# A change to a kernel

A Trainium2 kernel in raw Bass. Each change is traced through the code before it is run; then its result is given, and at the end why.

## The inputs

The reference program's inputs, by name, type and shape:

~~~text
x: float32 [6250, 160]
src: int32 [100000]
dst: int32 [100000]
edge_attr_10: float32 [100000, 10]
edge_attr_12: float32 [100000, 12]
edge_attr_3: float32 [100000, 3]
edge_attr_4: float32 [100000, 4]
edge_attr_64: float32 [100000, 64]
edge_attr_8: float32 [100000, 8]
node_vec1: float32 [6250, 1]
node_vec1_n2: float32 [6250, 1]
node_vec1_n3: float32 [6250, 1]
L0_gnn_W_sc0: float32 [64, 64]
L0_gnn_W_sc1: float32 [32, 32]
L0_gnn_W_l1_0: float32 [64, 64]
L0_gnn_W_l1_1: float32 [32, 32]
L0_gnn_W_fc1: float32 [12, 100]
L0_gnn_W_fc2: float32 [100, 192]
L0_gnn_W_l2_0: float32 [96, 64]
L0_gnn_W_l2_1: float32 [96, 32]
L1_gnn_Ws_sc_a: float32 [64, 64]
L1_gnn_Wv_sc_a: float32 [32, 32]
L1_gnn_Ws_sc_c: float32 [64, 64]
L1_gnn_Wv_sc_c: float32 [32, 32]
L1_gnn_Ws_l1_a: float32 [64, 64]
L1_gnn_Wv_l1_a: float32 [32, 32]
L1_gnn_Ws_l1_c: float32 [64, 64]
L1_gnn_Wv_l1_c: float32 [32, 32]
L1_gnn_W_fc1: float32 [10, 100]
L1_gnn_W_fc2: float32 [100, 192]
L1_gnn_Ws_l2_a: float32 [96, 96]
L1_gnn_Wv_l2_a: float32 [96, 96]
L1_gnn_Ws_l2_c: float32 [96, 96]
L1_gnn_Wv_l2_c: float32 [96, 96]
L1_gnn_Ws_l3: float32 [96, 64]
L1_gnn_Wv_l3: float32 [96, 32]
L2_gnn_W_skip0: float32 [64, 96]
L2_gnn_W_skip1: float32 [32, 32]
L2_gnn_W_nl0: float32 [64, 64]
L2_gnn_W_nl1: float32 [32, 32]
L2_gnn_W_fc1: float32 [64, 64]
L2_gnn_W_fc2: float32 [64, 224]
L2_gnn_W_out_s: float32 [96, 96]
L2_gnn_W_out_v: float32 [128, 32]
L3_gnn_sc_w0: float32 [64, 64]
L3_gnn_sc_w1: float32 [32, 32]
L3_gnn_lin1_w0: float32 [64, 64]
L3_gnn_lin1_w1: float32 [32, 32]
L3_gnn_fc_w1: float32 [8, 64]
L3_gnn_fc_w2: float32 [64, 192]
L3_gnn_lin2_w0: float32 [96, 64]
L3_gnn_lin2_w1: float32 [96, 32]
L3_gnn_lin3_w: float32 [96, 1]
~~~

## The kernel

This version passes the check below. Parts that the changes do not touch are left out, as marked.

~~~python
from contextlib import ExitStack
import numpy as np
import concourse.bass as bass
from concourse import mybir
F32 = mybir.dt.float32
I32 = mybir.dt.int32
BF16 = mybir.dt.bfloat16
U16 = mybir.dt.uint16
ALU = mybir.AluOpType
ACT = mybir.ActivationFunctionType
N = 6250
E = 100000
D = 160
BN = 123
NB = 51
NPAD = BN * NB
LAST = N - (NB - 1) * BN
EC = 782
EPAD = 128 * EC
NOKEY = NPAD - 1
G = 4
GE = 128 * G
NG = 252
ROWS = EPAD + GE
RA, RB = 36, 72
CHA, CHB = 34, 16
NCHA = EC // CHA
SB0, SB1 = 102, 144
SBU = (1, 1, 1, 1)
NT0 = 49
SLOOP = NT0 * sum(SBU)
assert SB0 + 2 * SLOOP + 2 * SB1 == EC and EC % CHA == 0
BLK, LAG = 4, 10
NEV, SKB = 5, 8
ND, KT = 13, 3
NBK = -(-NB // BLK)
def chunks(c0, n):
    return [(c, min(CHB, c0 + n - c)) for c in range(c0, c0 + n, CHB)]
BCH = [chunks(0, SB0), chunks(SB0 + SLOOP, SB1), chunks(SB0 + 2 * SLOOP + SB1, SB1)]
BL0 = [SB0, SB0 + SLOOP + SB1]
MAGIC = 12582912.0
C_S, C_X = float(np.sin(np.pi / 8)), float(np.cos(np.pi / 8))
R3 = float(np.sqrt(3.0))
LAYERS = [
    dict(t="A", kf=12, c0=0, hid=100, wn=192, vb=96, ch=128, nch=3, scale=float(1 / np.sqrt(12.0)), fn=ACT.Silu),
    dict(t="A", kf=10, c0=12, hid=100, wn=192, vb=96, ch=128, nch=3, scale=1.0, fn=ACT.Silu),
    dict(t="B", kf=64, c0=0, hid=64, wn=224, vb=128, ch=120, nch=4, scale=1.0, fn=ACT.Relu),
    dict(t="A", kf=8, c0=22, hid=64, wn=192, vb=96, ch=128, nch=3, scale=float(1 / np.sqrt(8.0)), fn=ACT.Silu),
]
YC, SRCC, LOCC = 30, 34, 35
SHC, DSTC, LOCB, POSC = 64, 69, 70, 71
_INS = [
# ... lines 53 to 61 left out
def program(nc, A, out):
    ctx = ExitStack()
    with ctx:
        def sb(name, shape, dt=F32):
            return ctx.enter_context(nc.sbuf_tensor(name, shape, dt))
        def sem(name):
            return ctx.enter_context(nc.semaphore(name))
        TA = nc.dram_tensor("TA", (ROWS, RA), F32).ap()
        TB = nc.dram_tensor("TB", (ROWS, RB), F32).ap()
        PB = nc.dram_tensor("PB", (EPAD, RB - 64), F32).ap()
        HT = nc.dram_tensor("HT", (NPAD, D), F32).ap()
        SC = nc.dram_tensor("SC", (NPAD, 192), F32).ap()
        X = sb("X", [BN, NB, D])
        ACC = sb("ACC", [128, NB * 4 * BN])
        WK = sb("WK", [128, 11736])
        NP = WK[:, 8704:11736]
        PS = ctx.enter_context(nc.psum_tensor("PS", [128, 4096], F32))
        ident = sb("ident", [128, 128])
        iota1 = sb("iota1", [128, BN])
        ZZ, Z3 = sb("ZZ", [BN, 2, NB]), sb("Z3", [BN, NB])
        Z1, Z2 = ZZ[:, 0, :], ZZ[:, 1, :]
        SA, SCC = sb("SA", [BN, NB]), sb("SCC", [BN, NB])
        STT = sb("STT", [BN, NB, 6])
        MV = sb("MV", [BN, NB, 2])
        VE, RS, NM = sb("VE", [BN, NB]), sb("RS", [BN, NB]), sb("NM", [BN, NB])
        ANG, KK, SN, CS = sb("ANG", [BN, NB]), sb("KK", [BN, NB]), sb("SN", [BN, NB]), sb("CS", [BN, NB])
        TI = [sb("TIA", [64, 256], I32), sb("TIB", [64, 256], I32)]
        BKO = [sb("BKOA", [128, 256]), sb("BKOB", [128, 256])]
        NIF = sb("NIF", [1, 1])
        NI = [sb("NIA", [1, 1], I32), sb("NIB", [1, 1], I32)]
        FLG = sb("FLG", [1, 1], I32)
        WS = [sb("WS0", [64, 128]), sb("WS1", [128, 128]), sb("WS2", [64, 160]), sb("WS3", [64, 128])]
        KV = [sb("KV0", [96, 192]), sb("KV1", [96, 2, 192]), sb("KV2", [96, 192]), sb("KV3", [96, 192])]
        F1 = [sb(f"F1_{l}", [p["kf"], p["hid"]]) for l, p in enumerate(LAYERS)]
        FB = [sb(f"FB{l}", [6 * p["kf"], p["hid"]], BF16) if l != 2 else None for l, p in enumerate(LAYERS)]
        at3 = {0: (24512, 24662), 1: (24762, 24912), 3: (23860, 25012)}
        FP3, FR = {}, {}
        for l, (a3, ar) in at3.items():
            nf, hid = LAYERS[l]["kf"], LAYERS[l]["hid"]
            FP3[l] = [ACC[0:nf, a3 + i * hid // 2:a3 + (i + 1) * hid // 2].bitcast(BF16) for i in range(3)]
            FR[l] = ACC[0:nf, ar:ar + hid]
        identb = sb("identb", [128, 128], BF16)
        F2 = [sb(f"F2_{l}", [p["hid"], p["wn"]]) for l, p in enumerate(LAYERS)]
        OS = [ACC[0:96, 24000 + o:24000 + o + n] for o, n in ((0, 64), (64, 128), (192, 96), (288, 64))]
        OV = [ACC[0:p, 24352 + o:24352 + o + n] for o, n, p in ((0, 32, 96), (32, 64, 96), (96, 32, 128), (128, 32, 96))]
        OS[1], OV[1] = (t.rearrange("p (a n) -> p a n", a=2) for t in (OS[1], OV[1]))
        WO = [sb(f"WO{l}", [p["ch"], p["nch"], (160, 320, 192, 160)[l]]) for l, p in enumerate(LAYERS)]
        L3W = sb("L3W", [96, 1])
        ZERO = sb("ZERO", [128, 1])
        RSC = sb("RSC", [128, 2])
        def wk(a, n, p=128):
            return WK[0:p, a:a + n]
        keyA, keyB = wk(0, EC).bitcast(I32), wk(EC, EC).bitcast(I32)
        nxt = wk(2 * EC, EC).bitcast(I32)
        rec = wk(3 * EC, EC)
# ... lines 117 to 119 left out
        PX = ACC[:, 0:EC * (RB - 64)].rearrange("p (c f) -> p c f", f=RB - 64)
        zero = wk(8 * EC, G * RB)
        masks = ACC[:, 0:NB * 391].bitcast(BF16).rearrange("p (b c) -> p b c", c=EC)
        tb0 = NB * 391
        kf, bq, cum, pos = (ACC[:, tb0 + i * EC:tb0 + (i + 1) * EC] for i in range(4))
        bb = ACC[:, tb0 + 4 * EC:tb0 + 4 * EC + 391].bitcast(BF16)
        z16 = ACC[:, tb0 + 4 * EC + 391:tb0 + 4 * EC + 782].bitcast(BF16)
        LT, ONE = NP[:, 0:128], NP[:, 128:256]
        CNT, INC, OFF = (NP[:, 256 + i * NB:256 + (i + 1) * NB] for i in range(3))
        CF = NP[:, 410:411]
        GI, CMP, BASF = NP[:, 640:896], NP[0:NB, 896:1152], NP[:, 1152:1408]
        GRP, DD, DDB, NGF = NP[0:NB, 411:412], NP[0:NB, 412:413], NP[0:NB, 1408:1536], NP[0:1, 413:414]
        ICC = NP[0:NB, 414:415]
        at = 0
        def take(n, p=128):
            nonlocal at
            v = WK[0:p, at:at + n]
            at += n
            return v
        TT = [take(G * RB) for _ in range(4)]
        GB = [take(G * D).rearrange("p (t f) -> p t f", t=G) for _ in range(2)]
        ET = [take(GE) for _ in range(2)]
        HH = [take(GE) for _ in range(2)]
        OH = [take(G * BN).rearrange("p (t f) -> p t f", t=G) for _ in range(2)]
        MS = [take(G * 480) for _ in range(2)]
# ... lines 145 to 151 left out
        assert at <= 11736, at
        twf = tw.rearrange("p t c f -> p (t c f)")
        XS = [twf[:, i * 144:(i + 1) * 144].bitcast(BF16).rearrange("p (t f) -> p t f", t=G) for i in range(4)]
        XR = twf[:, 576:624].rearrange("p (t f) -> p t f", t=G)
        SL = [tx.rearrange("p t c f -> p (t c f)")[:, u * RB:(u + 2) * RB] for u in range(4)]
# ... lines 157 to 162 left out
        EVL = [EV0, EV1, EV1, EV1]
        SK = [WK[0:BN, 4480 + i * SKB * 192:4480 + (i + 1) * SKB * 192].rearrange("p (j d) -> p j d", j=SKB) for i in range(2)]
        OUTB = WK[0:BN, 0:NB * D].rearrange("p (j d) -> p j d", j=NB)
        SB = 10
        SK3 = [WK[0:BN, NB * D + i * SB * D:NB * D + (i + 1) * SB * D].rearrange("p (j d) -> p j d", j=SB) for i in range(2)]
        OO = [WK[0:BN, 2432 + i * 192:2624 + i * 192] for i in range(2)]
        SG = [WK[0:BN, 2816 + i * 96:2912 + i * 96] for i in range(2)]
        FP = [WK[0:BN, 3008 + i * 160:3168 + i * 160] for i in range(2)]
        hz = [WK[0:BN, 3328 + i * 320:3648 + i * 320] for i in range(2)]
        RW = [NP[0:96, 1856 + i * 96:1952 + i * 96] for i in range(4)]
        RWT = [NP[0:96, 2368 + i * 96:2464 + i * 96] for i in range(4)]
        RW3s, RW3v = NP[0:96, 2880:2944], NP[0:96, 2944:2976]
        def bank(i, n=512, p=128):
            return PS[0:p, i * 512:i * 512 + n]
        psW = [PS[:, i * 1024:(i + 1) * 1024].rearrange("p (t f) -> p t f", t=G) for i in range(2)]
        psH, psT = bank(4), bank(5)
        psTb = bank(5).bitcast(BF16)
        psA = [bank(6), bank(7)]
        psN = [bank(0), bank(1)]
        psO = [bank(i) for i in (2, 3, 0, 1)]
        psC = [bank(4), bank(5)]
        nT, nR = [bank(4), bank(5)], [bank(6), bank(7)]
        s_key, s_x, s_ld, s_w, s_ws, s_sh = (sem(n) for n in ("s_key", "s_x", "s_ld", "s_w", "s_ws", "s_sh"))
        s_g, s_gm = sem("s_g"), sem("s_gm")
        s_d, s_a, s_p = sem("s_d"), sem("s_a"), sem("s_p")
        s_zf = sem("s_zf")
        s_cn, s_cp, s_pos, s_bk = sem("s_cn"), sem("s_cp"), sem("s_pos"), sem("s_bk")
        s_sq, s_sqd, s_shd = sem("s_sq"), sem("s_sqd"), sem("s_shd")
        s_fl, s_gc, s_gi, s_gd, s_gq, s_rk = (sem(n) for n in ("s_fl", "s_gc", "s_gi", "s_gd", "s_gq", "s_rk"))
        s_nx, s_tb, s_free, s_tab = sem("s_nx"), sem("s_tb"), sem("s_free"), sem("s_tab")
# ... lines 193 to 206 left out
        class Edge:
            def __init__(self, l):
                self.L = [sem(f"e{l}_L{i}") for i in range(4)]
                self.G = [sem(f"e{l}_G{i}") for i in range(2)]
                self.T, self.E, self.F1, self.S, self.F2, self.M, self.A, self.V, self.D, self.N = (
                    sem(f"e{l}_{n}") for n in ("T", "E", "F1", "S", "F2", "M", "A", "V", "D", "N"))
        EG = [Edge(l) for l in range(4)]
        block = ctx.enter_context(nc.Block())
        NKEYS = 2
        loads = []
        def kron(l, a, col, W):
            t = KV[l][:, a, :] if l == 1 else KV[l][:, :]
            for c in range(3):
                loads.append((t[32 * c:32 * c + 32, col + 32 * c:col + 32 * c + 32], W))
        w = A
        loads += [(WS[0][:, 0:64], w["L0_gnn_W_l1_0"]), (WS[0][:, 64:128], w["L0_gnn_W_sc0"])]
        kron(0, 0, 0, w["L0_gnn_W_l1_1"])
        kron(0, 0, 96, w["L0_gnn_W_sc1"])
        for a, s in enumerate("ac"):
            loads += [(WS[1][64 * a:64 * a + 64, 0:64], w[f"L1_gnn_Ws_l1_{s}"]),
                      (WS[1][64 * a:64 * a + 64, 64:128], w[f"L1_gnn_Ws_sc_{s}"])]
            kron(1, a, 0, w[f"L1_gnn_Wv_l1_{s}"])
            kron(1, a, 96, w[f"L1_gnn_Wv_sc_{s}"])
            loads += [(RW[a], w[f"L1_gnn_Ws_l2_{s}"]), (RW[2 + a], w[f"L1_gnn_Wv_l2_{s}"])]
        loads += [(RW3s, w["L1_gnn_Ws_l3"]), (RW3v, w["L1_gnn_Wv_l3"])]
        loads += [(WS[2][:, 0:64], w["L2_gnn_W_nl0"]), (WS[2][:, 64:160], w["L2_gnn_W_skip0"])]
        kron(2, 0, 0, w["L2_gnn_W_nl1"])
        kron(2, 0, 96, w["L2_gnn_W_skip1"])
        loads += [(WS[3][:, 0:64], w["L3_gnn_lin1_w0"]), (WS[3][:, 64:128], w["L3_gnn_sc_w0"])]
        kron(3, 0, 0, w["L3_gnn_lin1_w1"])
        kron(3, 0, 96, w["L3_gnn_sc_w1"])
        for l, n in enumerate(("L0_gnn_W_fc", "L1_gnn_W_fc", "L2_gnn_W_fc", "L3_gnn_fc_w")):
            loads += [(F1[l][:, :], w[n + "1"]), (F2[l][:, :], w[n + "2"])]
        loads += [(OS[0], w["L0_gnn_W_l2_0"]), (OV[0], w["L0_gnn_W_l2_1"]),
                  (OS[2], w["L2_gnn_W_out_s"]), (OV[2], w["L2_gnn_W_out_v"]),
                  (OS[3], w["L3_gnn_lin2_w0"]), (OV[3], w["L3_gnn_lin2_w1"]),
                  (L3W[:, :], w["L3_gnn_lin3_w"])]
        places = []
        for l, p in enumerate(LAYERS):
            ns = 96 if l == 2 else 64
            for a in range(2 if l == 1 else 1):
                o_s = OS[l][:, a, :] if l == 1 else OS[l]
                o_v = OV[l][:, a, :] if l == 1 else OV[l]
                blocks = [(0, 96, a * 160, ns, o_s)]
                blocks += [(96 + c * p["vb"], p["vb"], a * 160 + ns + 32 * c, 32, o_v) for c in range(3)]
                for f0, m, col, nn, src in blocks:
                    for k in range(p["nch"]):
                        x0, x1 = max(f0, k * p["ch"]), min(f0 + m, (k + 1) * p["ch"])
                        if x0 < x1:
                            places.append((WO[l][x0 - k * p["ch"]:x1 - k * p["ch"], k, col:col + nn],
                                           src[x0 - f0:x1 - f0, :]))
        def ended(lo, t):
            j = t - 1 if lo == 2 else t
            return j // BLK if 0 <= j < NB and (j % BLK == BLK - 1 or j == NB - 1) else None
        for l in (0, 1, 3):
            nf = LAYERS[l]["kf"]
            for i, k in enumerate((0, 1, 2, 0, 1, 0)):
                places.append((FB[l][nf * i:nf * (i + 1), :], FP3[l][k]))
        def htile(l, j):
            return slice(j * BN, (j + 1) * BN)
        def stored(ln, j):
            k = j % NEV
            return 16 * sum((2 if x >= 2 else 1) * sum(1 for y in range(j if x == ln else NB) if y % NEV == k)
                            for x in range(ln + 1))
        def all_stored(ln):
            return [16 * sum((2 if x >= 2 else 1) * sum(1 for y in range(NB) if y % NEV == k) for x in range(ln + 1))
                    for k in range(NEV)]
        def store(eng, ln, j):
            ev, sm = EVL[ln][j % NEV], s_hd[j % NEV]
            eng.wait_ge(s_ev, ln * NB + j + 1)
            eng.dma_start(HT[htile(ln, j), :], ev[:, 0:160]).then_inc(sm, 16)
            if ln >= 2:
                k = 192 if ln == 2 else 160
                eng.dma_start(SC[htile(ln, j), 0:k], ev[:, 160:160 + k]).then_inc(sm, 16)
        @block.sync
        def _(eng):
# ... lines 283 to 289 left out
            with nc.allow_non_contiguous_dma(reason="small strided weights"):
                for d, s in loads:
                    eng.dma_start(d, s).then_inc(s_w, 16)
                eng.dma_start(sh, A["e3"].rearrange("(p c) f -> p c f", p=128)).then_inc(s_sh, 16)
# ... lines 294 to 309 left out
            def rows_b(t, c, m, sm):
                st = t[:, 0:m * RB].rearrange("p (c f) -> p c f", f=RB)
                eng.dma_start(st[:, :, 0:64], ev[:, c:c + m, :] if isinstance(c, int) else ev[:, bass.ds(c, m), :])\
                   .then_inc(sm, 16)
                eng.dma_start(st[:, :, 64:RB], pv[:, c:c + m, :] if isinstance(c, int) else pv[:, bass.ds(c, m), :])\
                   .then_inc(sm, 16)
# ... lines 316 to 320 left out
            eng.wait_ge(s_wz, 5)
            for d, o in places:
                eng.dma_start(d, o).then_inc(s_wo, 16)
            def put(j):
                eng.wait_ge(s_xo, NB * 3 + j + 1)
                r = BN if j < NB - 1 else LAST
                eng.dma_start(out[j * BN:j * BN + r, :], X[0:r, j, :]).then_inc(s_out, 16)
            for l, p in enumerate(LAYERS):
                e, b = EG[l], 0 if p["t"] == "A" else 1
                R, T = (RA, TA) if b == 0 else (RB, TB)
# ... lines 331 to 338 left out
                def load(i, u):
                    eng.wait_ge(e.M, i * 4 + (u + 1))
                    eng.wait_ge(e.N, i * 4 + (u + 1))
                    r = eng.value_load(TI[b][32:33, bass.ds(i * 4 + (u + 1), 1)], min_val=0, max_val=EPAD)
                    eng.dma_start(TT[u][:, 0:G * R], T[bass.ds(r, GE), :].rearrange("(p t) f -> p (t f)", t=G))\
                       .then_inc(e.L[u], 16)
                if l < 2:
                    def slot(i, u):
                        if not isinstance(i, int) or l:
                            eng.wait_ge(s_bs[u], i * (16 * SBU[u]) + 16 * SBU[u] * NT0 * l)
                            eng.sem_inc(s_sep, 1)
                        rows_b(SL[u], i * sum(SBU) + (BL0[l] + sum(SBU[:u])), SBU[u], s_bl[u])
# ... lines 351 to 375 left out
                    def skip_rows(q):
                        m = min(SKB, NB - q * SKB)
                        eng.dma_start(SK[q % 2][:, 0:m, :],
                                      SC[q * SKB * BN:(q * SKB + m) * BN, 0:192].rearrange("(j p) d -> p j d", p=BN))\
                           .then_inc(s_sk[0][q % 2], 16)
# ... lines 381 to 404 left out
        def _(eng):
# ... lines 406 to 413 left out
            eng.wait_ge(s_g, 8)
            eng.memset(ident[:, :], 0.0).then_inc(s_g, 1)
            eng.memset(LT, 1.0).then_inc(s_g, 1)
            eng.wait_ge(s_g, 10)
# ... lines 418 to 426 left out
            eng.iota(iota1[:, :], [[1, BN]], base=1, channel_multiplier=0,
                     allow_small_or_imprecise_dtypes=True).then_inc(s_g, 1)
            eng.iota(GI[:, :], [[1, 256]], base=-1, channel_multiplier=0,
                     allow_small_or_imprecise_dtypes=True).then_inc(s_gm, 1)
            k = 0
            def fill(st, sl):
                eng.tensor_copy(st[:, :, SRCC:SRCC + 1].bitcast(I32), keyB[:, sl].unsqueeze(2)).then_inc(s_prep, 1)
                eng.tensor_scalar(st[:, :, LOCC:LOCC + 1], keyA[:, sl].unsqueeze(2), 1.0, None, ALU.add).then_inc(s_prep, 1)
            def place(T, ps, st, sm):
                for q in range(st.shape[1]):
                    eng.indirect_dma_start(out=T[:, :], out_offset=bass.IndirectOffsetOnAxis(ap=ps(q), axis=0),
                                           in_=st[:, q, :], in_offset=None).then_inc(sm, 16)
# ... lines 439 to 500 left out
                def follow(i, u):
                    eng.wait_ge(e.A, i * 4 + (u + 2))
                    eng.sem_inc(s_sep, 1)
                def gather(i, u):
                    idx = TT[u][:, 0:G * R].rearrange("p (t f) -> p t f", t=G)
                    eng.wait_ge(e.L[u], i * 16 + 16)
                    eng.wait_ge(e.M, i * 4 + (u + 3))
                    eng.sem_inc(s_sep, 1)
                    for t in range(G):
                        eng.indirect_dma_start(
                            out=GB[u % 2][:, t, :], out_offset=None, in_=HT[:, :],
                            in_offset=bass.IndirectOffsetOnAxis(ap=idx[:, t, vc:vc + 1].bitcast(I32), axis=0))\
                           .then_inc(e.G[u % 2], 16)
                def scatter(i, u):
                    r = SBU[u]
                    st = SL[u][:, 0:r * RB].rearrange("p (c f) -> p c f", f=RB)
                    eng.wait_ge(s_bl[u], i * 32 + (32 * NT0 * l + 32))
                    eng.sem_inc(s_sep, 1)
                    place(TB, lambda q: st[:, q, POSC:POSC + 1].bitcast(I32), st, s_bs[u])
# ... lines 520 to 537 left out
        def _(eng):
# ... lines 539 to 541 left out
            for b in range(NKEYS):
# ... lines 543 to 545 left out
                if b == 0:
                    eng.matmul(psO[1][:, 72:73], ONE, CF, start=True, stop=True)
                eng.matmul(psO[1][0:NB, 64:65], CNT, ONE[:, 0:1], start=True, stop=True).then_inc(s_cp, 1)
                eng.wait_ge(s_gc, b + 1)
                eng.matmul(psC[1][0:NB, 0:1], LT[0:NB, 0:NB], GRP, start=True, stop=True)
                eng.matmul(psC[1][:, 1:2], ONE[0:NB, :], GRP, start=True, stop=True).then_inc(s_gi, 1)
                eng.wait_ge(s_gd, b + 1)
                eng.matmul(psC[0][:, 0:256], ONE[0:NB, :], CMP, start=True, stop=True)
                eng.matmul(psC[0][:, 256:512], DDB, CMP, start=True, stop=True).then_inc(s_gq, 1)
            eng.wait_ge(s_w, 16 * len(loads))
            for i in range(4):
                m = eng.transpose(psN[0][0:96, i * 96:(i + 1) * 96], RW[i], ident[0:96, 0:96])
            m.then_inc(s_rt, 1)
            eng.wait_ge(s_rc, 1)
            for a in range(2):
                eng.matmul(psN[1][0:96, a * 96:a * 96 + 64], RWT[a], RW3s, start=True, stop=True)
                m = eng.matmul(psN[1][0:96, a * 96 + 64:a * 96 + 96], RWT[2 + a], RW3v, start=True, stop=True)
            m.then_inc(s_rt, 1)
            def phase(lo, ln):
                def tnode(j):
# ... lines 566 to 570 left out
                    if base + j >= 2:
                        eng.wait_ge(s_ht, base + j - 1)
                    o, i_ = nT[j % 2], ident[0:BN, 0:BN]
                    if ln == 1:
                        eng.transpose(o[:, 0:BN], hz[j % 2][:, 0:128], i_)
# ... lines 576 to 581 left out
                def mnode(j):
# ... lines 583 to 588 left out
                    if ln == 2:
                        eng.matmul(o[:, 0:64], t[0:64, 0, 0:BN], WS[2][:, 0:64], start=True, stop=True)
                        eng.matmul(o[:, 160:256], t[0:64, 0, 0:BN], WS[2][:, 64:160], start=True, stop=True)
                        eng.matmul(o[:, 64:160], t[0:96, 1, 0:BN], KV[2][:, 0:96], start=True, stop=True)
                        m = eng.matmul(o[:, 256:352], t[0:96, 1, 0:BN], KV[2][:, 96:192], start=True, stop=True)
                    else:
                        v = o[:, 0:320].rearrange("p (a f) -> p a f", a=2)
                        r = 128 if ln == 1 else 64
                        eng.matmul(v[:, :, 0:64], t[0:r, 0, 0:BN], WS[ln][:, :], start=True, stop=True)
                        if ln == 1:
                            for a in range(2):
                                m = eng.matmul(v[:, :, 64:160], t[0:96, 1 + a, 0:BN], KV[1][:, a, :], start=(a == 0), stop=(a == 1))
                        else:
                            m = eng.matmul(v[:, :, 64:160], t[0:96, 1, 0:BN], KV[ln][:, :], start=True, stop=True)
                    m.then_inc(s_po, 1)
                ch, nch = (LAYERS[lo or 0][x] for x in ("ch", "nch"))
                acc = ACC[0:ch, 0:NB * nch * BN].rearrange("p (j k n) -> p j k n", j=NB, k=nch)
                def mout(j):
                    base = lo * NB
                    if j >= 4:
                        if lo == 2:
                            eng.wait_ge(s_o, j - 3)
                        elif lo == 3:
                            eng.wait_ge(s_ox, j - 3)
                        else:
# ... lines 614 to 619 left out
                if lo is not None:
                    eng.wait_ge(s_wo, 16 * len(places))
                if lo == 3:
                    for j in range(NB):
                        m = eng.matmul(nT[0][0:BN, j:j + 1], acc[0:96, j, 0, :], L3W[:, :], start=True, stop=True)
                    m.then_inc(s_pa, 1)
                for t in range(NB + (LAG if ln is not None else 0)):
# ... lines 627 to 638 left out
            for l, p in enumerate(LAYERS):
                kf_, hid, wn, ch, nch = (p[x] for x in ("kf", "hid", "wn", "ch", "nch"))
                nm = ch * nch
                base = l * NB
                e, b = EG[l], 0 if p["t"] == "A" else 1
                R = RA if b == 0 else RB
                eng.wait_ge(s_xn, base + NB)
                eng.wait_ge(s_ev, base + NB)
                eng.wait_ge(s_bk, NKEYS)
                n = eng.value_load(NI[b][0:1, 0:1], min_val=NT0 + 1, max_val=NG // 4 - 1)
                def edge_t(i, u, d):
                    u2, c = (u + d) % 4, (u + d) // 4
                    ef = TT[u2][:, 0:G * R].rearrange("p (t f) -> p t f", t=G)
                    eng.wait_ge(e.L[u2], i * 16 + (16 * c + 16))
                    if not (isinstance(i, int) and i * 4 + u + d == 0):
                        eng.wait_ge(e.E, i * 4 + (u + d))
                    if l != 2:
                        if d == 3:
                            eng.wait_ge(e.D, i * (4 * ND) + (u + 1) * ND)
                        else:
                            eng.wait_ge(s_xp, min(l, 2) + 1)
                    eng.sem_inc(s_sep, 1)
                    for t in range(G):
                        if l != 2:
                            m = eng.transpose(psTb[0:6 * kf_, t * 128:(t + 1) * 128], XS[u2][:, t, 0:6 * kf_], identb[:, :])
                            continue
                        m = eng.transpose(psT[0:kf_, t * 128:(t + 1) * 128], ef[:, t, p["c0"]:p["c0"] + kf_], ident[:, :])
                    m.then_inc(e.T, 1)
                def edge_f1(i, u, d):
                    q = (u + d) % 2
                    eng.wait_ge(e.E, i * 4 + (u + d + 1))
                    if not (isinstance(i, int) and i * 4 + u + d == 0):
                        eng.wait_ge(e.S, i * 4 + (u + d))
                    eng.sem_inc(s_sep, 1)
                    if l != 2:
                        m = eng.matmul(psH[0:hid, :], FB[l][:, :], ET[q].bitcast(BF16)[0:6 * kf_, 0:GE], start=True, stop=True)
                    else:
                        m = eng.matmul(psH[0:hid, :], F1[l][:, :], ET[q][0:kf_, :], start=True, stop=True)
                    m.then_inc(e.F1, 1)
                def edge_f2(i, u, d):
                    q = (u + d) % 2
                    eng.wait_ge(e.S, i * 4 + (u + d + 1))
                    eng.wait_ge(e.M, i * 4 + (u + d + 3))
                    for t in range(G):
                        m = eng.matmul(psW[q][:, t, 0:wn], HH[q][0:hid, t * 128:(t + 1) * 128], F2[l][:, :],
                                       start=True, stop=True)
                    m.then_inc(e.F2, 1)
                def edge_a(i, u):
                    q = u % 2
                    ms = MS[q][:, 0:G * nm].rearrange("p (t f) -> p t f", t=G)
                    eng.wait_ge(e.M, i * 4 + (u + 5))
                    eng.wait_ge(e.N, i * 4 + (u + 5))
                    eng.wait_ge(e.V, i * 4 + (u + 1))
                    for k in range(nch):
                        for t in range(G):
                            m = eng.matmul(psA[q][0:ch, k * BN:(k + 1) * BN], ms[:, t, k * ch:(k + 1) * ch], OH[q][:, t, :],
                                           start=(t == 0), stop=(t == G - 1))
                    m.then_inc(e.A, 1)
                eng.wait_ge(s_wo, 16 * len(places))
                edge_t(0, 0, 0)
                edge_t(0, 0, 1)
# ... lines 700 to 703 left out
                eng.wait_ge(s_az, l + 1)
                eng.matmul(psA[1][0:ch, 0:nch * BN], ACC[0:1, 0:ch], ACC[0:1, 0:nch * BN], start=True, stop=True).then_inc(e.A, 1)
                with eng.Fori(0, n) as i:
                    for u in range(4):
# ... lines 708 to 711 left out
                eng.wait_ge(e.T, n * 4 + 3)
                eng.wait_ge(e.F1, n * 4 + 2)
                eng.wait_ge(e.F2, n * 4 + 1)
                eng.wait_ge(e.E, n * 4 + 2)
                eng.wait_ge(e.S, n * 4 + 2)
# ... lines 717 to 719 left out
        def _(eng):
            own = 0
            eng.wait_ge(s_sq, 1)
            eng.activation(bq, bq, ACT.Sqrt, scale=1.0 / 3.0).then_inc(s_sqd, 1)
            def phase(lo, ln):
                if ln is not None:
                    eng.sem_inc(EG[ln].N, 4)
                def root(k):
                    eng.wait_ge(s_ve, ln * NBK + k + 1)
                    sl = slice(k * BLK, min(NB, (k + 1) * BLK))
                    eng.activation(VE[:, sl], VE[:, sl], ACT.Sqrt).then_inc(s_sd, 1)
                def hid_(j):
                    base = ln * NB
                    eng.wait_ge(s_st, ln * NBK + j // BLK + 1)
                    if ln == 1 and j >= 4:
                        eng.wait_ge(s_hz, j - 3)
                    elif j >= 4:
                        eng.wait_ge(s_tp, base + j - 3)
                    elif ln:
                        eng.wait_ge(s_tp, base)
                        if ln == 2:
                            eng.wait_ge(s_hz, NB)
                    eng.activation(h[j % 4], X[:, j, :], ACT.Relu, bias=NM[:, j:j + 1], scale=RS[:, j:j + 1])\
                       .then_inc(s_h, 1)
                def evac(j):
                    base = ln * NB
                    eng.wait_ge(s_po, base + j + 1)
                    if stored(ln, j):
                        eng.wait_ge(s_hd[j % NEV], stored(ln, j))
                    if base + max(j - NEV + 1, 0):
                        eng.wait_ge(s_xn, base + max(j - NEV + 1, 0))
                    w = 352 if ln == 2 else 320
                    eng.activation(EVL[ln][j % NEV][:, 0:w], nR[j % 2][0:BN, 0:w], ACT.Copy,
                                   scale=Z1[:, j:j + 1] if ln in (0, 3) else 1.0).then_inc(s_ev, 1)
                def gate(j):
                    eng.wait_ge(s_o, j + 1)
                    if j >= 2:
                        eng.wait_ge(s_xo, 2 * NB + j - 1)
                    eng.activation(SG[j % 2], OO[j % 2][:, 0:96], ACT.Sigmoid).then_inc(s_sg, 1)
                def clear(j):
                    if j == 0:
                        eng.wait_ge(s_wz, 5)
                        if lo == 1:
                            a = NB * LAYERS[1]["nch"] * BN
                            eng.activation(ACC[:, a:], ZERO[:, :].to_broadcast([128, NB * BN]), ACT.Copy)
                    eng.wait_ge(s_oo, lo * NB + j + 1)
                    m = LAYERS[lo]["nch"] * BN
                    x = eng.activation(ACC[:, j * m:(j + 1) * m], ZERO[:, :].to_broadcast([128, m]), ACT.Copy)
                    if j == NB - 1:
                        x.then_inc(s_az, 1)
                def spare(j):
                    eng.wait_ge(s_oo, lo * NB + j + 1)
                    eng.activation(OUTB[:, j, :], psO[j % 4][0:BN, 0:160], ACT.Copy).then_inc(s_ox, 1)
                if lo == 3:
                    eng.wait_ge(s_tl, 1)
                for t in range(NB + (LAG + 1 if ln is not None else 0)):
                    n = t - LAG
                    if lo == 3:
                        spare(t)
                        if t == 11:
                            eng.wait_ge(s_an, 1)
                            eng.activation(SN[:, :], SN[:, :], ACT.Sin).then_inc(s_sn, 1)
                            eng.activation(CS[:, :], CS[:, :], ACT.Sin).then_inc(s_sn, 1)
                    if lo == 2 and 1 <= t <= NB:
                        gate(t - 1)
                    if lo in (0, 1) and 2 <= t < NB + 2:
                        clear(t - 2)
                    if ln is not None:
# ... lines 788 to 792 left out
                        if n >= 1:
                            evac(n - 1)
                        if n >= 2 and ln < 3:
                            store(eng, ln, n - 2)
                if ln is not None and ln < 3:
                    store(eng, ln, NB - 1)
            phase(None, 0)
            for l, p in enumerate(LAYERS):
                kf_, hid, vb = p["kf"], p["hid"], p["vb"]
                base = l * NB
                e, b = EG[l], 0 if p["t"] == "A" else 1
                eng.wait_ge(s_bk, NKEYS)
                n = eng.value_load(NI[b][0:1, 0:1], min_val=NT0 + 1, max_val=NG // 4 - 1)
                def edge_e(i, u, d):
                    eng.wait_ge(e.T, i * 4 + (u + d + 1))
                    if not (isinstance(i, int) and i * 4 + u + d < 2):
                        eng.wait_ge(e.F1, i * 4 + (u + d - 1))
                    if l != 2:
                        m = eng.activation(ET[(u + d) % 2].bitcast(BF16)[0:6 * kf_, 0:GE], psTb[0:6 * kf_, 0:GE], ACT.Copy)
                    else:
                        m = eng.activation(ET[(u + d) % 2][0:kf_, :], psT[0:kf_, :], ACT.Copy)
                    m.then_inc(e.E, 1)
                def edge_s(i, u, d):
                    eng.wait_ge(e.F1, i * 4 + (u + d + 1))
                    if not (isinstance(i, int) and i * 4 + u + d < 2):
                        eng.wait_ge(e.F2, i * 4 + (u + d - 1))
                    eng.activation(HH[(u + d) % 2][0:hid, :], psH[0:hid, :], p["fn"], scale=p["scale"]).then_inc(e.S, 1)
                edge_e(0, 0, 0)
                edge_e(0, 0, 1)
                edge_s(0, 0, 0)
                edge_s(0, 0, 1)
                def edge_n(i, u):
                    q = u % 2
                    R, y1 = (RB, SHC) if l == 2 else (RA, YC + 1)
                    tb = TT[u][:, 0:G * R].rearrange("p (t f) -> p t f", t=G)
                    m4 = MS[q][:, 0:G * (96 + 3 * vb)].rearrange("p (t f) -> p t f", t=G)
                    eng.wait_ge(e.D, i * (4 * ND) + (u * ND + KT))
                    for t in range(G):
                        for c in range(3):
                            m = eng.activation(m4[:, t, 96 + vb * c:160 + vb * c], tt_[q][:, t, :], ACT.Copy,
                                               scale=tb[:, t, y1 + c:y1 + c + 1])
                    m.then_inc(e.N, 1)
                with eng.Fori(0, n) as i:
# ... lines 836 to 842 left out
        def _(eng):
            own = 0
            def v(ins):
                nonlocal own
                own += 1
                ins.then_inc(s_d, 1)
                return own
            def w_(k=None):
                eng.wait_ge(s_d, own if k is None else k)
# ... lines 852 to 854 left out
            def rank(ps, b, sm):
                k = 0
                v_ = 0
                for q in range(NB):
                    t = (cum, kf)[q % 2]
                    eng.tensor_tensor_scan(t, masks[:, q, :], z16, OFF[:, q:q + 1], ALU.add, ALU.add).then_inc(sm, 1)
                    v_ += 1
                    eng.wait_ge(sm, v_)
                    eng.copy_predicated(pos, masks[:, q, :].bitcast(U16), t).then_inc(sm, 1)
                    v_ += 1
                eng.wait_ge(sm, v_)
                eng.tensor_copy(ps, pos).then_inc(s_pos, 1)
            for b, key in enumerate((keyA, keyB)):
                v(eng.tensor_scalar(kf, key, 1.0, None, ALU.add))
                w_()
                if b == 0:
                    v(eng.scalar_tensor_tensor(out=cum, in0=nxt, scalar=1.0, in1=kf, op0=ALU.add, op1=ALU.is_lt,
                                               accum_out=CF))
                v(eng.tensor_scalar(bq, kf, float(-(BN + 1) // 2), 1.0 / BN, ALU.add, ALU.mult))
                w_()
                v(eng.tensor_scalar(bq, bq, MAGIC, -MAGIC, ALU.add, ALU.add))
# ... lines 876 to 938 left out
            w_()
            eng.tensor_tensor(bq, kf, rec, ALU.add).then_inc(s_sq, 1)
            eng.wait_ge(s_sqd, 1)
            v(eng.reciprocal(rec, bq))
# ... lines 943 to 948 left out
            eng.sem_inc(s_tb, 1)
            eng.wait_ge(s_w, 16 * len(loads))
            eng.wait_ge(s_g, 12)
            r32 = float(1 / np.sqrt(32.0))
            r96 = float(1 / np.sqrt(96.0))
            def mul(t, c):
                v(eng.tensor_scalar(t, t, float(c), None, ALU.mult))
# ... lines 956 to 995 left out
            def phase(lo, ln):
# ... lines 997 to 1000 left out
                def stats(k):
                    js = range(k * BLK, min(NB, (k + 1) * BLK))
                    sl = slice(js[0], js[-1] + 1)
                    if lo is not None:
                        eng.wait_ge(s_xo, lo * NB + js[-1] + 1)
                    for j in js:
                        v(eng.bn_stats(STT[:, j, :], X[:, j, :]))
                    w_()
                    for j in js:
                        v(eng.bn_aggr(MV[:, j, :], STT[:, j, :]))
                    w_()
                    eng.tensor_scalar(VE[:, sl], MV[:, sl, 1], 1e-5, None, ALU.add).then_inc(s_ve, 1)
                def norm(k):
                    sl = slice(k * BLK, min(NB, (k + 1) * BLK))
                    eng.wait_ge(s_sd, ln * NBK + k + 1)
                    v(eng.reciprocal(RS[:, sl], VE[:, sl]))
                    w_()
                    eng.scalar_tensor_tensor(out=NM[:, sl], in0=MV[:, sl, 0], scalar=-1.0, in1=RS[:, sl],
                                             op0=ALU.mult, op1=ALU.mult).then_inc(s_st, 1)
                def hscale(j):
                    eng.wait_ge(s_h, NB + j + 1)
                    if j >= 2:
                        eng.wait_ge(s_tp, NB + j - 1)
                    for c0, m in ((0, 64), (64, 96)):
                        o = hz[j % 2][:, 2 * c0:2 * c0 + 2 * m].rearrange("p (a f) -> p a f", a=2)
                        x = eng.tensor_tensor(o, h[j % 4][:, c0:c0 + m].unsqueeze(1).to_broadcast([BN, 2, m]),
                                              ZZ[:, :, j:j + 1].to_broadcast([BN, 2, m]), ALU.mult)
                    x.then_inc(s_hz, 1)
                def hcopy(j):
                    base = ln * NB
                    eng.wait_ge(s_tp, base + j + 1)
                    if base + j >= 2:
                        eng.wait_ge(s_po, base + j - 1)
                    t, o = hT[j % 2], nT[j % 2].rearrange("p (a n) -> p a n", a=4)
                    r, a = (128, 3) if ln == 1 else (64, 2)
                    eng.tensor_copy(t[0:r, 0, 0:BN], o[0:r, 0, 0:BN])
                    eng.tensor_copy(t[0:96, 1:a, 0:BN], o[0:96, 1:a, 0:BN]).then_inc(s_ht, 1)
                def xnode(j):
                    eng.wait_ge(s_ev, ln * NB + j + 1)
                    if ln < 2:
                        eng.tensor_tensor(X[:, j, :], X[:, j, :], EVL[ln][j % NEV][:, 160:320], ALU.add).then_inc(s_xn, 1)
                    else:
                        eng.sem_inc(s_xn, 1)
# ... lines 1044 to 1068 left out
                def fin2(j):
                    eng.wait_ge(s_sg, j + 1)
                    o, s, f = OO[j % 2], SG[j % 2], FP[j % 2]
                    v(eng.tensor_tensor(f[:, 0:64], o[:, 0:64], s[:, 0:64], ALU.mult))
                    v(eng.tensor_tensor(f[:, 64:160].rearrange("p (c w) -> p c w", c=3),
                                        o[:, 96:192].rearrange("p (c w) -> p c w", c=3),
                                        s[:, 64:96].unsqueeze(1).to_broadcast([BN, 3, 32]), ALU.mult))
                    w_()
                    eng.tensor_tensor(X[:, j, :], X[:, j, :], f, ALU.add).then_inc(s_xo, 1)
                def xout(j):
# ... lines 1079 to 1082 left out
                    if lo == 0:
                        eng.scalar_tensor_tensor(out=X[:, j, :], in0=o[:, 0:160], scalar=Z1[:, j:j + 1], in1=X[:, j, :],
                                                 op0=ALU.mult, op1=ALU.add).then_inc(s_xo, 1)
                    elif lo == 1:
                        v(eng.scalar_tensor_tensor(out=X[:, j, :], in0=o[:, 0:160], scalar=SA[:, j:j + 1], in1=X[:, j, :],
                                                   op0=ALU.mult, op1=ALU.add))
                        w_()
                        eng.scalar_tensor_tensor(out=X[:, j, :], in0=o[:, 160:320], scalar=SCC[:, j:j + 1], in1=X[:, j, :],
                                                 op0=ALU.mult, op1=ALU.add).then_inc(s_xo, 1)
                    elif lo == 2:
                        eng.wait_ge(s_sk[0][j // SKB % 2], 16 * (j // SKB // 2 + 1))
                        if j >= 2:
# ... lines 1095 to 1105 left out
                for t in range(NB + (LAG + 1 if ln is not None else 0)):
                    n = t - LAG
                    if lo is not None and t < NB:
                        xout(t)
                    if lo == 2 and 1 <= t <= NB:
                        fin2(t - 1)
                    if ln is not None:
                        if ln == 1 and 0 <= n + 2 < NB:
                            hscale(n + 2)
                        if 0 <= n + 1 < NB:
# ... lines 1116 to 1122 left out
                        if k is not None:
                            norm(k)
                if lo == 2 and ln is None:
                    fin2(NB - 1)
                if lo is not None:
                    eng.wait_ge(s_xo, (lo + 1) * NB)
            phase(None, 0)
            for l, p in enumerate(LAYERS):
# ... lines 1131 to 1134 left out
                R = RA if b == 0 else RB
# ... lines 1136 to 1141 left out
                def parts(u):
                    c0, kf = p["c0"], p["kf"]
                    ef = TT[u][:, 0:G * RA].rearrange("p (t f) -> p t f", t=G)[:, :, c0:c0 + kf]
                    x, xr = XS[u], XR[:, :, 0:kf]
                    hh = x[:, :, 0:3 * kf].rearrange("p t (a f) -> p t a f", a=3)
                    mm = x[:, :, 3 * kf:5 * kf].rearrange("p t (a f) -> p t a f", a=2)
                    return (lambda: eng.tensor_copy(hh, ef.unsqueeze(2).to_broadcast([128, G, 3, kf])),
                            lambda: eng.tensor_tensor(xr, ef, x[:, :, 0:kf], ALU.subtract),
                            (lambda: eng.tensor_copy(mm, xr.unsqueeze(2).to_broadcast([128, G, 2, kf])),
                             lambda: eng.tensor_tensor(x[:, :, 5 * kf:6 * kf], xr, x[:, :, 3 * kf:4 * kf], ALU.subtract)))
                if l != 2:
                    eng.wait_ge(s_xn, NB * (l + 1))
                    for x in range(NEV):
                        eng.wait_ge(s_hd[x], all_stored(l)[x])
                    for u in range(3):
                        eng.wait_ge(e.L[u], 16)
                        x0, x1, x2 = parts(u)
                        for x in (x0, x1) + x2:
                            v(x())
                            w_()
                    eng.sem_inc(s_xp, 1)
                def bucket(i, u):
                    return eng.value_load(TI[b][0:1, bass.ds(i * 4 + u, 1)], min_val=0, max_val=NB - 1)
                def add(i, u, q, j):
                    eng.wait_ge(e.A, i * 4 + (u + 4))
                    eng.tensor_tensor(acc[:, bass.ds(j, 1), :], acc[:, bass.ds(j, 1), :],
                                      psA[q][0:ch, 0:na].unsqueeze(1), ALU.add).then_inc(e.V, 1)
                with eng.Fori(0, n) as i:
                    for u in range(4):
# ... lines 1171 to 1176 left out
                        W = psW[q]
                        done = 0
                        def op(ins):
                            nonlocal done
                            ins.then_inc(e.D, 1)
                            done += 1
                            return done
                        def need(k):
                            eng.wait_ge(e.D, i * (4 * ND) + (u * ND + k))
# ... lines 1186 to 1194 left out
                        if l != 2:
# ... lines 1196 to 1199 left out
                            kp = op(eng.tensor_tensor(tp[q], e1, y1b.to_broadcast([128, G, 3, 32]), ALU.mult))
                            eng.wait_ge(e.F2, i * 4 + (u + 1))
                            eng.wait_ge(e.N, i * 4 + (u + 4))
                            kt = op(eng.tensor_tensor(tt_[q], W[:, :, 64:128], e0, ALU.mult))
# ... lines 1204 to 1226 left out
                        else:
                            need(1)
                            kp = op(eng.tensor_tensor(tp[q], e1, y1b.to_broadcast([128, G, 3, 32]), ALU.mult))
                            eng.wait_ge(e.F2, i * 4 + (u + 1))
                            eng.wait_ge(e.N, i * 4 + (u + 4))
                            kt = op(eng.tensor_tensor(tt_[q], W[:, :, 64:128], e0, ALU.mult))
# ... lines 1233 to 1262 left out
                eng.wait_ge(e.V, n * 4 + 1)
                eng.wait_ge(e.F1, n * 4 + 2)
                eng.wait_ge(e.F2, n * 4 + 1)
                eng.wait_ge(e.T, n * 4 + 3)
                if l < 2:
# ... lines 1268 to 1273 left out
def kernel(**inputs):
# ... lines 1275 to 1279 left out
    def rows(t, n):
        return _np.concatenate([t, _np.zeros((n - t.shape[0],) + t.shape[1:], t.dtype)])
    def key(t):
        return _np.concatenate([t, _np.full((EPAD - E,), NOKEY, t.dtype)])
# ... lines 1284 to 1297 left out
    for name in _INS:
        t = host[name]
        arrays[f"in_{name}"] = t
        args[name] = nc.dram_tensor(f"in_{name}", t.shape, _mybir.dt.from_np(t.dtype), kind="ExternalInput").ap()
    o = nc.dram_tensor("out_0", (N, D), _mybir.dt.float32, kind="ExternalOutput").ap()
# ... lines 1303 to 1308 left out
~~~

## The check

Each version is built for the chip and then run in the instruction-level simulator with its race detector on. The run must end, and the outputs must be finite and agree with the reference within bounds. A version can fail by a data race, a semaphore race, a deadlock, NaN or inf, wrong values, a read of memory that it has not written, or a refusal by the build. The simulator fills memory that was never written with NaN and refuses most reads of bytes that still belong to an earlier tile.

## Change 1, to the kernel above

~~~diff
--- before.py
+++ after.py
@@ -92,8 +92,9 @@
         FLG = sb("FLG", [1, 1], I32)
         WS = [sb("WS0", [64, 128]), sb("WS1", [128, 128]), sb("WS2", [64, 160]), sb("WS3", [64, 128])]
         KV = [sb("KV0", [96, 192]), sb("KV1", [96, 2, 192]), sb("KV2", [96, 192]), sb("KV3", [96, 192])]
-        F1 = [sb(f"F1_{l}", [p["kf"], p["hid"]]) for l, p in enumerate(LAYERS)]
-        FB = [sb(f"FB{l}", [6 * p["kf"], p["hid"]], BF16) if l != 2 else None for l, p in enumerate(LAYERS)]
+        F1 = [sb(f"F1_{l}", [128 if l == 2 else p["kf"], p["hid"]]) for l, p in enumerate(LAYERS)]
+        FB = [sb(f"FB{l}", [112 if l == 3 else 6 * p["kf"], p["hid"]], BF16) if l != 2 else None
+              for l, p in enumerate(LAYERS)]
         at3 = {0: (24512, 24662), 1: (24762, 24912), 3: (23860, 25012)}
         FP3, FR = {}, {}
         for l, (a3, ar) in at3.items():
@@ -101,7 +102,7 @@
             FP3[l] = [ACC[0:nf, a3 + i * hid // 2:a3 + (i + 1) * hid // 2].bitcast(BF16) for i in range(3)]
             FR[l] = ACC[0:nf, ar:ar + hid]
         identb = sb("identb", [128, 128], BF16)
-        F2 = [sb(f"F2_{l}", [p["hid"], p["wn"]]) for l, p in enumerate(LAYERS)]
+        F2 = [sb(f"F2_{l}", [128 if l >= 2 else p["hid"], p["wn"]]) for l, p in enumerate(LAYERS)]
         OS = [ACC[0:96, 24000 + o:24000 + o + n] for o, n in ((0, 64), (64, 128), (192, 96), (288, 64))]
         OV = [ACC[0:p, 24352 + o:24352 + o + n] for o, n, p in ((0, 32, 96), (32, 64, 96), (96, 32, 128), (128, 32, 96))]
         OS[1], OV[1] = (t.rearrange("p (a n) -> p a n", a=2) for t in (OS[1], OV[1]))
@@ -177,6 +178,7 @@
         psW = [PS[:, i * 1024:(i + 1) * 1024].rearrange("p (t f) -> p t f", t=G) for i in range(2)]
         psH, psT = bank(4), bank(5)
         psTb = bank(5).bitcast(BF16)
+        psHH = [bank(4)[:, 0:256], bank(5)[:, 256:512]]
         psA = [bank(6), bank(7)]
         psN = [bank(0), bank(1)]
         psO = [bank(i) for i in (2, 3, 0, 1)]
@@ -236,7 +238,12 @@
         kron(3, 0, 0, w["L3_gnn_lin1_w1"])
         kron(3, 0, 96, w["L3_gnn_sc_w1"])
         for l, n in enumerate(("L0_gnn_W_fc", "L1_gnn_W_fc", "L2_gnn_W_fc", "L3_gnn_fc_w")):
-            loads += [(F1[l][:, :], w[n + "1"]), (F2[l][:, :], w[n + "2"])]
+            k, h_ = LAYERS[l]["kf"], LAYERS[l]["hid"]
+            loads += [(F1[l][0:k, :], w[n + "1"]), (F2[l][0:h_, :], w[n + "2"])]
+            if l == 2:
+                loads += [(F1[l][64:128, :], w[n + "1"])]
+            if l >= 2:
+                loads += [(F2[l][64:128, :], w[n + "2"])]
         loads += [(OS[0], w["L0_gnn_W_l2_0"]), (OV[0], w["L0_gnn_W_l2_1"]),
                   (OS[2], w["L2_gnn_W_out_s"]), (OV[2], w["L2_gnn_W_out_v"]),
                   (OS[3], w["L3_gnn_lin2_w0"]), (OV[3], w["L3_gnn_lin2_w1"]),
@@ -262,6 +269,8 @@
             nf = LAYERS[l]["kf"]
             for i, k in enumerate((0, 1, 2, 0, 1, 0)):
                 places.append((FB[l][nf * i:nf * (i + 1), :], FP3[l][k]))
+                if l == 3:
+                    places.append((FB[l][64 + nf * i:64 + nf * (i + 1), :], FP3[l][k]))
         def htile(l, j):
             return slice(j * BN, (j + 1) * BN)
         def stored(ln, j):
@@ -652,17 +661,26 @@
                     eng.wait_ge(e.L[u2], i * 16 + (16 * c + 16))
                     if not (isinstance(i, int) and i * 4 + u + d == 0):
                         eng.wait_ge(e.E, i * 4 + (u + d))
+                    if l >= 2 and d == 3:
+                        eng.wait_ge(e.S, i * 4 + (u + 3))
                     if l != 2:
                         if d == 3:
                             eng.wait_ge(e.D, i * (4 * ND) + (u + 1) * ND)
                         else:
                             eng.wait_ge(s_xp, min(l, 2) + 1)
                     eng.sem_inc(s_sep, 1)
-                    for t in range(G):
-                        if l != 2:
+                    if l < 2:
+                        for t in range(G):
                             m = eng.transpose(psTb[0:6 * kf_, t * 128:(t + 1) * 128], XS[u2][:, t, 0:6 * kf_], identb[:, :])
-                            continue
-                        m = eng.transpose(psT[0:kf_, t * 128:(t + 1) * 128], ef[:, t, p["c0"]:p["c0"] + kf_], ident[:, :])
+                    else:
+                        for t in range(2):
+                            for a in (0, 64):
+                                if l == 2:
+                                    m = eng.matmul(psT[a:a + 64, t * 128:(t + 1) * 128], ef[:, a // 32 + t, 0:64],
+                                                   ident[:, :], start=True, stop=True)
+                                else:
+                                    m = eng.transpose(psTb[a:a + 48, t * 128:(t + 1) * 128],
+                                                      XS[u2][:, a // 32 + t, 0:48], identb[:, :])
                     m.then_inc(e.T, 1)
                 def edge_f1(i, u, d):
                     q = (u + d) % 2
@@ -670,18 +688,30 @@
                     if not (isinstance(i, int) and i * 4 + u + d == 0):
                         eng.wait_ge(e.S, i * 4 + (u + d))
                     eng.sem_inc(s_sep, 1)
-                    if l != 2:
+                    if l < 2:
                         m = eng.matmul(psH[0:hid, :], FB[l][:, :], ET[q].bitcast(BF16)[0:6 * kf_, 0:GE], start=True, stop=True)
                     else:
-                        m = eng.matmul(psH[0:hid, :], F1[l][:, :], ET[q][0:kf_, :], start=True, stop=True)
+                        for a in (0, 64):
+                            if l == 2:
+                                m = eng.matmul(psHH[a // 64][a:a + 64, :], F1[l][a:a + 64, :], ET[q][a:a + 64, 0:256],
+                                               start=True, stop=True)
+                            else:
+                                m = eng.matmul(psHH[a // 64][a:a + 64, :], FB[l][a:a + 48, :],
+                                               ET[q].bitcast(BF16)[a:a + 48, 0:256], start=True, stop=True)
                     m.then_inc(e.F1, 1)
                 def edge_f2(i, u, d):
                     q = (u + d) % 2
                     eng.wait_ge(e.S, i * 4 + (u + d + 1))
                     eng.wait_ge(e.M, i * 4 + (u + d + 3))
-                    for t in range(G):
-                        m = eng.matmul(psW[q][:, t, 0:wn], HH[q][0:hid, t * 128:(t + 1) * 128], F2[l][:, :],
-                                       start=True, stop=True)
+                    if l < 2:
+                        for t in range(G):
+                            m = eng.matmul(psW[q][:, t, 0:wn], HH[q][0:hid, t * 128:(t + 1) * 128], F2[l][:, :],
+                                           start=True, stop=True)
+                    else:
+                        for t in range(2):
+                            for a in (0, 64):
+                                m = eng.matmul(psW[q][:, a // 32 + t, 0:wn], HH[q][a:a + 64, t * 128:(t + 1) * 128],
+                                               F2[l][a:a + 64, :], start=True, stop=True)
                     m.then_inc(e.F2, 1)
                 def edge_a(i, u):
                     q = u % 2
@@ -807,16 +837,24 @@
                     eng.wait_ge(e.T, i * 4 + (u + d + 1))
                     if not (isinstance(i, int) and i * 4 + u + d < 2):
                         eng.wait_ge(e.F1, i * 4 + (u + d - 1))
-                    if l != 2:
+                    if l < 2:
                         m = eng.activation(ET[(u + d) % 2].bitcast(BF16)[0:6 * kf_, 0:GE], psTb[0:6 * kf_, 0:GE], ACT.Copy)
+                    elif l == 2:
+                        m = eng.activation(ET[(u + d) % 2][:, 0:256], psT[:, 0:256], ACT.Copy)
                     else:
-                        m = eng.activation(ET[(u + d) % 2][0:kf_, :], psT[0:kf_, :], ACT.Copy)
+                        m = eng.activation(ET[(u + d) % 2].bitcast(BF16)[0:112, 0:256], psTb[0:112, 0:256], ACT.Copy)
                     m.then_inc(e.E, 1)
                 def edge_s(i, u, d):
                     eng.wait_ge(e.F1, i * 4 + (u + d + 1))
                     if not (isinstance(i, int) and i * 4 + u + d < 2):
                         eng.wait_ge(e.F2, i * 4 + (u + d - 1))
-                    eng.activation(HH[(u + d) % 2][0:hid, :], psH[0:hid, :], p["fn"], scale=p["scale"]).then_inc(e.S, 1)
+                    hh = HH[(u + d) % 2]
+                    if l < 2:
+                        m = eng.activation(hh[0:hid, :], psH[0:hid, :], p["fn"], scale=p["scale"])
+                    else:
+                        for a in (0, 64):
+                            m = eng.activation(hh[a:a + 64, 0:256], psHH[a // 64][a:a + 64, :], p["fn"], scale=p["scale"])
+                    m.then_inc(e.S, 1)
                 edge_e(0, 0, 0)
                 edge_e(0, 0, 1)
                 edge_s(0, 0, 0)
~~~

### Trace

1. Hunks in order.
 - `F1[2]`, `FB[3]`, `F2[2]`, `F2[3]` grow to 128, 112, 128, 128 partitions.
 - `psHH` names bank 4 columns 0:256 and bank 5 columns 256:512.
 - `loads` gains a copy of `F1[2]` at 64:128 and of `F2[2]`, `F2[3]` at 64:128.
 - `places` gains six copies into `FB[3]` rows 64:112.
 - `edge_t` gets a wait on `e.S` for l>=2, d==3, and splits its output over partitions 0 and 64.
 - `edge_f1` and `edge_f2` become pairs at rows 0 and 64.
 - `edge_e` copies 128 or 112 partitions by 256 columns.
 - `edge_s` becomes two activations with one increment.

2. Space and loads. An SBUF tensor with fewer partitions reserves its bytes on all 128, so the taller tensors add nothing per partition. The counts are `16 * len(loads)` and `16 * len(places)`, so they follow the lists. `F2[l][0:h_]` has h_=64, and the copy fills 64:128. For layer 3, nf=8: i=0 fills 64:72 and i=5 fills 104:112, with the same k order 0,1,2,0,1,0 as rows 0:48. Each new weight row has a writer before PE's waits on `s_w` and `s_wo`.

3. Mapping. At a=0, t=0,1 take edge subtiles 0,1; at a=64, `a // 32 + t` gives 2,3. They land in `psT[a:a+64, t*128:...]`, then `ET[a:a+64, 0:256]`, then `HH[a:a+64, 0:256]`, then `psW[q][:, a // 32 + t]`. The subtile index returns unchanged. Layer 3 does the same with 48 rows per half.

4. Operands. Layer 2's product is `ef.T @ ident`, K=128, M=64, N=128: a transpose. Could a non-finite row now spread over columns? Such a row would already have poisoned every column through the one-hot product in `edge_a`, so finite data in the passing kernel covers it. The F1 pair has K=64 (or 48), M=64, N=256; stationary and moving both start at partition 0 or 64, and so does the output. F2 has K=64, M=128, N=224 or 192. All fit one bank and the 0/64 starts.

5. Do two row tiles write one bank? The Trainium skill's PSUM page says that different row tiles must not write one bank at once. F1: a=0 goes to bank 4, a=64 to bank 5. F2: `psW[q]` is 1024 columns in four pieces of 256, so pieces 0,1 are bank 2q and 2,3 bank 2q+1. Row tile 0 keeps to bank 2q and row tile 64 to 2q+1. Closed.

6. Bank 5 now holds both `psT` (fp32 columns 0:256, or bf16 0:256 = bytes 0:512) and `psHH[1]` (columns 256:512). The bytes are disjoint, but bank and quadrants 64:128 are shared, so order is needed. Each matmul there is a complete group, so cleared bits lose no partial sum.

7. Steady loop, m = 4i+u. The end counts give T(m+3), F1(m+2), F2(m+1), A(m) on PE, and E(m+2), S(m+2) on ACT. F1(m+2) waits `e.E` >= m+3, so E(m+2) has finished its bank 5 read; S >= m+2 covers the old `psHH` data. ACT's next PSUM read is S(m+2), which waits for F1(m+2). Then T(m+3) waits `e.S` >= m+3, so the read of `psHH[1]` has finished. E(m+3) waits for T(m+3). With F1 before T, every bank 5 pair is ordered.

8. Could that wait deadlock? At m=0 it asks for S >= 3, hence F1 of tile 2. If `edge_t` stood before `edge_f1` in the loop body, PE would stop forever. The body's order is in lines 708-711, left out, so this is not settled by print. The added value u+3 is the exact one for F1-first; under T-first the E wait alone would already order bank 5, because ACT's S(m+1) precedes E(m+2).

9. Prologue. T2 has d=2, so it gets no new wait. Of ACT's counts it waits E >= 2 only. If it came after F1_0, S_0 could read `psHH[1]` while T2 writes bank 5, partitions 64:128. If it precedes F1_0, then S_0 needs F1_0, which follows T2 in completion order, and F1_1 waits S >= 1. Printed lines show T0, T1; lines 700-703 are left out. ACT's prologue is grouped e0, e1, s0, s1, and a grouped T,T,T,F1,F1,F2 fits the four hidden lines. Open, with a clean reading available.

10. Slot reuse. E(m+2) waits F1 >= m+1, so F1(m), the last reader of its `ET` slot, is done. S(m+2) waits F2 >= m+1, the same for `HH`. In `edge_s` only the second activation increments; ScalarE is strict FIFO, and `edge_n` has the same form. For PE pairs, the TensorE page says matmuls complete in program order, so the last increment covers both row tiles.

11. Layer 3's copy reads `psTb[0:112, 0:256]`, while the transposes write only 0:48 and 64:112. Who wrote partitions 48:64? Layer 2's `psT[0:64, ...]` covered columns 0:256, and the node transposes in `nT[1]` (bank 5) covered partitions 0:64, columns 0:123, as `hcopy`'s read shows. So these bytes are written, earlier and in order; not a never-written read. They are fp32 words read as bf16 halves. A low half with exponent bits all ones reads as NaN or inf, and about 1 in 256 random halves does.

12. Does that value go anywhere? `ET` rows 48:64 receive it. The layer 3 F1 matmuls read `[a:a+48]`, rows 0:48 and 64:112 only. `FB[3]` rows 48:64 are unread as well. Nothing reaches an output. It fails only if a non-finite intermediate in an unused row is itself refused; no printed line decides this.

13. Layer boundary. PE ends with `e.E` and `e.S` >= n*4+2, so all copies and activations out of banks 4 and 5 are finished before node transposes reuse them. Layers 0 and 1 keep their old branches.

14. Weighing. No fault is certain from printed lines. The remaining risks are dead NaN patterns in `ET` rows 48:64, T2's place in the hidden prologue, and the hidden loop order. The riskiest new access is the PE write of bank 5 beside ACT's read of `psHH[1]`; `eng.wait_ge(e.S, i * 4 + (u + 3))` closes it in the loop. The forecast is a pass, with real doubt.

Verdict before the run: it passes the check (chance of passing: 60 in 100).

### Result

The version produced NaN or inf.

~~~text
NonfiniteError: PS has 5 nan elements, 0.017438616071428572%
~~~

## Trying a fix

Step 11 found this fault, and step 12 left its refusal open. Five NaN at 0.017438616% make 28672 elements, which is 112 × 256: `edge_e`'s layer 3 read `psTb[0:112, 0:256]` of `PS`, with rows 48:64 unwritten by its transposes. Two copies must name only the written rows.

~~~diff
--- before.py
+++ after.py
@@ -843,5 +843,6 @@
                         m = eng.activation(ET[(u + d) % 2][:, 0:256], psT[:, 0:256], ACT.Copy)
                     else:
-                        m = eng.activation(ET[(u + d) % 2].bitcast(BF16)[0:112, 0:256], psTb[0:112, 0:256], ACT.Copy)
+                        for a in (0, 64):
+                            m = eng.activation(ET[(u + d) % 2].bitcast(BF16)[a:a + 48, 0:256], psTb[a:a + 48, 0:256], ACT.Copy)
                     m.then_inc(e.E, 1)
                 def edge_s(i, u, d):
~~~

The copies now read exactly what the transposes wrote and fill exactly what the F1 pair reads, so stale halves are never touched. The increment stays one per tile, on the second copy; ScalarE is strict FIFO, as `edge_s` and `edge_n` already rely on. Layer 2 needs no such split, since it writes all 128 rows. The remaining risk is a race report over bank 5 from the left-out prologue or loop order, which the first failure may have hidden. Chance of passing: 84 in 100.

The patched version passed the check.

The pass confirms that the gap rows were the fault, and no race report over bank 5 followed; it was not run on a chip. The patch cures the stale read and adds no wait. It gives up the single copy per tile in layer 3 for two under one increment. No other printed place needs mending: layer 2's copy reads 128 rows that its products write. The prologue and loop order named in the forecast stay left out of print.

## Why change 1 failed

The check lists "NaN or inf" as a failure and does not limit it to outputs, so a copy must read only rows that hold finite values in the dtype it reads them in. Before the change, the layer 3 transposes wrote `psTb[0:6 * kf_, ...]` and `edge_e` read the same 48 rows, so no older word was read.

By the code only the checker objects: `FB[l][a:a + 48, :]` and the `ET` operand never read rows 48:64, so no output on a chip would depend on them (not run).

The trace in hindsight. Step 11 found the place and the mechanism, and step 12 correctly showed that the values reach no output. The error is in step 12's close, "no printed line decides this". The printed check points one way: beside finite outputs it lists "NaN or inf" without limiting it to outputs, and the message names PS, which is not an output.

Step 11 also stopped at a rate without counting. The gap of 16 partitions holds 128 low halves in each, 2048 in all, so at 1 in 256 about 8 would be non-finite if all the mantissas are roughly random. Words that `ACT.Relu` left at zero do not count, but with half of them zero about 4 remain, so a clean read was still improbable. That turns the "dead NaN patterns" of step 14 from a remaining risk into the leading forecast.

Step 14 then set the order questions in the prologue and loop beside it and called the bank 5 access the riskiest, although step 9 had an acceptable reading and step 7's counts held. Step 4's claim that a non-finite row would already have poisoned every column was asserted without tracing the rows. The patched version keeps the layer 2 product unchanged and passes, so no non-finite row caused a failure there.

To carry over. When a change splits a PSUM write into partition groups but evacuates them with one wider copy, compare the rows written with the rows read. If the gap holds older fp32 words and is read as bf16, count the halves that can be NaN, even when nothing later uses them.
